# A change to a kernel

A Trainium2 kernel in Tile for eight cores. Each change is traced through the code before it is run; then its result is given, and at the end why.

## The inputs

From the reference program:

~~~python
kernel_name = 'mk_macaron_d1_jaxref_r2_6da5e8'
~~~

The reference program's inputs, by name, type and shape, before any split over the cores:

~~~text
L0_attn_x: bfloat16 [8, 1024, 512]
L0_attn_Wq: bfloat16 [512, 512]
L0_attn_bq: bfloat16 [512]
L0_attn_Wk: bfloat16 [512, 512]
L0_attn_bk: bfloat16 [512]
L0_attn_Wv: bfloat16 [512, 512]
L0_attn_bv: bfloat16 [512]
L0_attn_Wo: bfloat16 [512, 512]
L0_attn_bo: bfloat16 [512]
L0_ffn_w_router: bfloat16 [512, 32]
L0_ffn_w_gate: bfloat16 [32, 512, 512]
L0_ffn_w_up: bfloat16 [32, 512, 512]
L0_ffn_w_down: bfloat16 [32, 512, 512]
~~~

## The kernel

This version passes the check below. Parts that the changes do not touch are left out, as marked.

~~~python
import numpy as np
import concourse.bass as bass
import concourse.tile as tile
from concourse import mybir, replica_groups
from concourse.replica_groups import CoreAddress
F32 = mybir.dt.float32
F16 = mybir.dt.float16
BF16 = mybir.dt.bfloat16
I32 = mybir.dt.int32
U32 = mybir.dt.uint32
ALU = mybir.AluOpType
ACT = mybir.ActivationFunctionType
AX = mybir.AxisListType
GROUPS = [list(range(8))]
T, D, E, C = 8192, 512, 32, 320
MS = 108
CS = 3 * MS
EPS = 1e-5
# ... lines 19 to 25 left out
def _consts():
    p = np.arange(128)
    j = np.arange(8)
    c = np.arange(CS)
    slot = (c % MS) * 3 + c // MS
    slot = np.where(slot < C, slot, -1)
    e = np.arange(E)
    f32 = np.concatenate(
        [
            np.tile(e - 64.0, (128, 1)),
            np.tile((e % 4) * 8 * CS + (e // 4) * CS, (128, 1)),
        ],
# ... lines 38 to 44 stand in the diff
        [
            (p[:, None] < p[None, :]),
            np.ones((128, 128)),
            np.eye(128),
            np.tile(slot, (128, 1)),
            tid1,
            tid2,
            np.tile(e - 64.0, (128, 8)),
# ... lines 53 to 55 left out
    ).astype(np.float16)
    r, a = p[:32] // 4, p[:32] % 4
    s4 = (a[:, None] == np.arange(4)[None, :]).astype(np.float16)
    sel = np.concatenate([s4, s4 * (1024.0 * r[:, None])], 1).astype(np.float16)
    mask = np.repeat((np.arange(8)[None, :] < np.arange(8)[:, None])[:, :, None], 128, 2)
    inv = 1.0 / 10000.0 ** (np.arange(0, 32, 2, dtype=np.float32) / 32)
    fr = np.arange(1024, dtype=np.float32)[None, :] * inv[:, None]
    ang = np.tile(fr, (8, 1))
    rope = np.stack([np.cos(ang), np.sin(ang)], 1).astype(np.float16)
    return f32, f16, sel, mask.astype(np.float16), rope
def kernel(tc, ins, outs):
    nc = tc.nc
    from contextlib import ExitStack
    x_in = ins["L0_attn_x"]
    xflat = x_in.rearrange("b t d -> (b t) d") if hasattr(x_in, "rearrange") else x_in[:, :, :].rearrange("b t d -> (b t) d")
    out = outs[0]
    pid = nc.partition_id()
    cf32, cf16, csel, cmask, crope = _consts()
    import ml_dtypes
    with ExitStack() as st:
# ... lines 76 to 81 stand in the diff
                out=x0[:, 4 * h : 4 * h + 4, :],
                in_=x_in[bass.ds(pid, 1), 512 * h : 512 * h + 512, :].rearrange("b (j p) d -> p (b j) d", p=128),
            )
        kf16 = cp.tile([128, cf16.shape[1]], F16, name="kf16")
        nc.scalar.dma_start(out=kf16[:], in_=nc.inline_tensor(cf16, name="kf16c")[:, :])
        wr = cp.tile([128, 4, E], BF16, name="wr")
        nc.scalar.dma_start(out=wr[:], in_=ins["L0_ffn_w_router"][:, :].rearrange("(k p) e -> p k e", p=128))
        kf32 = cp.tile([128, 64], F32, name="kf32")
        nc.scalar.dma_start(out=kf32[:], in_=nc.inline_tensor(cf32, name="kf32c")[:, :])
        ksel = cp.tile([32, 8], F16, name="ksel")
        nc.scalar.dma_start(out=ksel[:], in_=nc.inline_tensor(csel, name="kselc")[:, :])
        kmask = cp.tile([8, 128], F16, name="kmask")
        nc.sync.dma_start(
            out=kmask[:],
            in_=nc.inline_tensor(cmask, name="kmaskc")[bass.ds(pid, 1), :, :].rearrange("b r p -> (b r) p"),
        )
        U, ones, ident = kf16[:, 0:128], kf16[:, 128:256], kf16[:, 256:384]
        slotc = kf16[:, 384 : 384 + CS]
        tids = [kf16[:, 384 + CS + 256 * i : 384 + CS + 256 * (i + 1)] for i in range(2)]
        o = 384 + CS + 512
        eio = kf16[:, o : o + 256].rearrange("p (j e) -> p j e", e=E)
        perm = kf16[:, o + 256 : o + 384]
        rbase = kf32[:, 32:64].unsqueeze(1).to_broadcast([128, 8, 32])
# ... lines 105 to 158 stand in the diff
                scalar1=-0.5,
                scalar2=1597463007.0,
# ... lines 161 to 173 stand in the diff
                    in0=src(i),
                    scalar1=mv[:rows, i, 0:1],
                    scalar2=y[:rows, i : i + 1],
# ... lines 177 to 182 stand in the diff
                for k in range(4):
                    nc.tensor.transpose(
                        pt[:, k, :rows], src[:rows, i, 128 * k : 128 * k + 128], ident[:rows, :rows]
                    )
                eng = nc.scalar.copy if i % 2 == 0 else nc.vector.tensor_copy
# ... lines 188 to 241 stand in the diff
                for s in range(1, 8):
                    nc.tensor.matmul(
                        prb[:, s * E : 256], lhsT=ones, rhs=OHf[:, : (8 - s) * E], start=False, stop=False
                    )
                nc.tensor.matmul(
                    pr,
                    lhsT=kmask[:],
                    rhs=call[:].unsqueeze(1).to_broadcast([8, 8, E]),
# ... lines 250 to 252 left out
                LT = sp.tile([128, 8, E], F16, name=f"LT{l}")
                nc.vector.tensor_tensor(
                    out=LT[:], in0=OH[:], in1=tids[l].rearrange("p (j e) -> p j e", e=E), op=ALU.mult
                )
                t2 = sp.tile([128, 8, E], F32, name=f"t2{l}")
                nc.vector.tensor_tensor(
                    out=t2[:], in0=pr.rearrange("p (j e) -> p j e", e=E), in1=OH[:], op=ALU.mult
                )
# ... lines 261 to 267 stand in the diff
                    )
                    nc.tensor.matmul(
                        ptab[0:32, 0:CS], lhsT=LT[:, j, :], rhs=OP[:, j, :], start=(j == 0), stop=(j == 7)
                    )
                tab = sp.tile([32, CS], F16, name=f"tab{l}")
                nc.vector.tensor_copy(out=tab[:], in_=ptab[0:32, 0:CS])
                tin = sp.tile([32, CS], F16, name=f"tin{l}")
                with tc.collective(replica_groups=GROUPS, shared_outs=[tin[:]], sems=1) as cc:
                    inc = cc.remote_dma_broadcast_einops(
                        tin[:], tab[:], remote_sem=cc.sems[0], rearrange="R (S a) f -> S (R a) f"
                    )
                    cc.wait_inc(cc.sems[0], inc, acquire=[tin[:]])
                ind = sp.tile([32, CS], F16, name=f"ind{l}")
                nc.vector.tensor_scalar(out=ind[:], in0=tin[:], scalar1=1.0, scalar2=None, op0=ALU.min)
                pib = bank("yp")
                pidx = pib[:, 0:12].rearrange("p (i a) -> p i a", a=4)
                for i in range(3):
                    cols = slice(i * MS, (i + 1) * MS)
                    nc.tensor.matmul(pidx[:MS, i, :], lhsT=tin[:, cols], rhs=ksel[:, 0:4], start=True, stop=False)
                    nc.tensor.matmul(pidx[:MS, i, :], lhsT=ind[:, cols], rhs=ksel[:, 4:8], start=False, stop=True)
                gi = sp.tile([128, 3, 4], I32, name=f"gi{l}")
                nc.vector.tensor_scalar(
                    out=gi[:MS], in0=pidx[:MS], scalar1=-1.0, scalar2=0.0, op0=ALU.add, op1=ALU.max
                )
# ... lines 292 to 304 stand in the diff
                gate = sp.tile([128, 8], F32, name=f"gate{l}")
                nc.vector.tensor_reduce(out=gate[:], in_=L[:], axis=AX.X, op=ALU.add)
                nc.vector.reciprocal(out=gate[:], in_=gate[:])
                acc = sp.tile([128, 8], F32, name=f"acc{l}")
                nc.vector.tensor_scalar(
                    out=acc[:], in0=pos[:], scalar1=float(C), scalar2=0.5, op0=ALU.is_lt, op1=ALU.mult
                )
                nc.vector.tensor_tensor(out=gate[:], in0=gate[:], in1=acc[:], op=ALU.mult)
                nc.vector.tensor_tensor(out=t2[:], in0=OH[:], in1=rbase, op=ALU.mult)
                rowf = sp.tile([128, 8], F32, name=f"rowf{l}")
                nc.vector.tensor_reduce(out=rowf[:], in_=t2[:], axis=AX.X, op=ALU.add)
                posc = sp.tile([128, 8], F32, name=f"posc{l}")
                nc.vector.tensor_scalar(
                    out=posc[:], in0=pos[:], scalar1=float(C - 1), scalar2=None, op0=ALU.min
                )
                nc.vector.tensor_tensor(out=rowf[:], in0=rowf[:], in1=posc[:], op=ALU.add)
                rowi = sp.tile([128, 8], I32, name=f"rowi{l}")
                nc.vector.tensor_copy(out=rowi[:], in_=rowf[:])
                yv = ytab[l][:, :].rearrange("(a r p i) d -> a r p (i d)", a=4, r=8, i=3)
# ... lines 324 to 332 stand in the diff
                    transpose_tiles(pp, xgn, 3, MS, xT, lambda i: MS * i)
                    hT = hp.tile([128, 4, CS], BF16, name="hT")
                    for mf in range(4):
                        gp = bank("gp")
                        up = bank("up")
                        for w, ps in ((wg, gp), (wu, up)):
                            for k in range(4):
                                nc.tensor.matmul(
                                    ps[:, 0:CS],
                                    lhsT=w[:, a, k, 128 * mf : 128 * mf + 128],
                                    rhs=xT[:, k, :],
                                    start=(k == 0),
                                    stop=(k == 3),
                                )
                        sg = hp.tile([128, CS], BF16, name="sg")
                        nc.scalar.activation(out=sg[:], in_=gp[:, 0:CS], func=ACT.Silu)
                        nc.vector.tensor_tensor(out=hT[:, mf, :], in0=up[:, 0:CS], in1=sg[:], op=ALU.mult)
                    yS = hp.tile([128, 3, D], BF16, name="yS")
# ... lines 351 to 357 stand in the diff
                                start=(k == 0),
# ... lines 359 to 371 stand in the diff
                        out=gy[:, j, :],
                        out_offset=None,
                        in_=ytab[l][:, :],
                        in_offset=bass.IndirectOffsetOnAxis(ap=rowi[:, j : j + 1], axis=0),
                    )
                    fin(j, gy, gate)
# ... lines 378 to 421 stand in the diff
                    for k in range(4):
                        nc.tensor.matmul(
                            pm[:],
                            lhsT=wT[n][:, k, 128 * g : 128 * g + 128],
                            rhs=xaT[:, k, cs],
                            start=(k == 0),
                            stop=(k == 3),
                        )
                    q0 = wk.tile([128, 512], F16, name="q0")
                    nc.scalar.activation(
                        out=q0[:], in_=pm[:], func=ACT.Identity, bias=bqkf[:, bi, g : g + 1], scale=1.0
                    )
                    pr = pp.tile([128, 512], F32, name="pr")
                    nc.tensor.matmul(pr[:], lhsT=perm, rhs=q0[:], start=True, stop=True)
                    ta = wk.tile([128, 512], F16, name="ta")
                    tb = wk.tile([128, 512], F16, name="tb")
                    nc.vector.tensor_tensor(out=ta[:], in0=q0[:], in1=cossin[:, 0, cs], op=ALU.mult)
                    nc.vector.tensor_tensor(out=tb[:], in0=pr[:], in1=cossin[:, 1, cs], op=ALU.mult)
                    nc.vector.tensor_tensor(out=dst[:, g, cs], in0=ta[:], in1=tb[:], op=ALU.add)
                for h in range(2):
                    qk("k", kT, 1, 0, h)
                for h in range(2):
                    qk("q", qT, 0, 0, h)
# ... lines 445 to 451 stand in the diff
                            rhs=kT[32 * hd : 32 * hd + 32, 0, 512 * h : 512 * h + 512],
                            start=True,
                            stop=True,
                            tile_position=(32 * hd, 0),
                        )
                        nc.vector.tensor_reduce(
                            out=mx[:, 2 * hd + h : 2 * hd + h + 1], in_=ps[:], axis=AX.X, op=ALU.max
                        )
                m4 = ap_.tile([128, 4], F32, name="m4")
                nc.vector.tensor_reduce(
                    out=m4[:], in_=mx[:].rearrange("p (a b) -> p a b", b=2), axis=AX.X, op=ALU.max
                )
                m1 = ap_.tile([128, 1], F32, name="m1")
# ... lines 465 to 491 stand in the diff
                    qc, g, kp = steps[n]
                    cs = slice(256 * qc, 256 * qc + 256)
                    sl = [pss.tile([128, 2, 2, 256], F32, name="s2") for _ in range(2)]
                    for kk in range(2):
                        kt = 2 * kp + kk
                        for hd in range(4):
                            r0 = 32 * hd
                            nc.tensor.matmul(
                                sl[hd // 2][:, hd % 2, kk, :],
                                lhsT=kT[r0 : r0 + 32, g, 128 * kt : 128 * kt + 128],
                                rhs=qT[r0 : r0 + 32, g, cs],
# ... lines 503 to 507 left out
                    for s in sl:
                        P = pP.tile([128, 2, 2, 256], BF16, name="P")
                        nc.scalar.activation(out=P[:], in_=s[:], func=ACT.Exp, bias=cneg[:, 0:1], scale=sc)
                        P_of[n].append(P)
                def accum(n):
                    qc, g, kp = steps[n]
                    cs = slice(256 * qc, 256 * qc + 256)
                    if kp == 0:
                        av_of[g] = psa.tile([128, 2, 256], F32, name="av")
                    av = av_of[g]
                    P = P_of.pop(n)
                    for w in range(2):
                        for kk in range(2):
                            kt = 2 * kp + kk
                            for hd in range(4):
                                r0 = 32 * hd
                                hc = 128 * g + r0
                                nc.tensor.matmul(
                                    av[r0 : r0 + 32, w, :],
                                    lhsT=v[:, kt, hc : hc + 32] if w == 0 else ones[:, 0:32],
                                    rhs=P[hd // 2][:, hd % 2, kk, :],
                                    start=(w == 0 and kt == 0),
                                    stop=(w == 1 and kt == 7),
# ... lines 531 to 573 stand in the diff
            return halves[h][:]
        node = lambda arm, r: replica_groups.logical_to_physical_core_id(
            arm.logical - arm.logical % 8 + r, arm.node_id_4
        )
        shared = [t[:] for t in lands + halves]
        with tc.collective(replica_groups=GROUPS, shared_outs=shared, sems=2) as cc:
            for arm in tc.SwitchCoreId([mybir.EngineType.Pool], n=128):
                r = arm.logical % 8
                masks = [replica_groups.get_dma_mask_from_physical(node(arm, s), node(arm, 0)) for s in range(8)]
                dst = CoreAddress.from_physical(node(arm, 0))
                if not r:
                    cc.wait_entry_barrier(synchronizes=shared)
                for h in range(2):
                    if r:
                        cc.remote_dma(
                            slot(r, h).rearrange("p j d -> p (j d)"),
                            fo[:, 4 * h : 4 * h + 4, :].rearrange("p j d -> p (j d)"),
                            remote_sem=cc.sems[h],
                            pid=dst.pnc,
                            routing_id=dst.rid,
                            dma_engine_mask=masks[r],
                        )
                    else:
                        cc.wait_inc(
                            cc.sems[h],
                            sum(bin(x).count("1") for x in masks[1:]),
                            acquire=[slot(s, h) for s in range(1, 8)],
                        )
        with tc.If(pid == 0):
            for h in range(2):
                for r in range(8):
                    src = fo[:, 4 * h : 4 * h + 4, :] if r == 0 else slot(r, h)
                    nc.sync.dma_start(
                        out=out[r, 512 * h : 512 * h + 512, :].rearrange("(j p) d -> p j d", p=128), in_=src
                    )
~~~

## The check

Each version is built for the chip and then run in the instruction-level simulator with its race detector on. The run must end, and the outputs must be finite and agree with the reference within bounds. A version can fail by a data race, a semaphore race, a deadlock, NaN or inf, wrong values, a read of memory that it has not written, or a refusal by the build. The simulator fills memory that was never written with NaN and refuses most reads of bytes that still belong to an earlier tile. Tile gives a tile its slot at its first write; tiles of one tag take their slots in the order in which the code first writes them, while other ready work may be reordered; a deadlock over slots is found when the kernel is built. The race detector takes semaphore waits and drains, with what follows from them, as order. Queue order serves between TensorE's matmuls and transposes, except in the row-tile case below; on another engine it does not order a compute instruction's write after an earlier compute instruction's read, whatever the distance. It also counts as data races, when nothing orders them, two engines on one PSUM bank and 32-partition quadrant, reads included; two matmuls from different row tiles of one tiling mode into one bank and quadrant; and two Pool instructions in which different Q7 cores both read or both write the same 16 partitions, the cores being counted from each operand's start partition. A wait on an engine's compute instruction covers its earlier compute instructions. Most reads of SBUF or PSUM bytes last written under another tensor's name are refused, padding included.

## Change 1, to the kernel above

~~~diff
--- before.py
+++ after.py
@@ -38,7 +38,7 @@
         1,
     ).astype(np.float32)
     tid1 = np.repeat(j[None, :] * 128 + p[:, None] + 1, E, axis=1)
-    tid2 = np.repeat(p[:, None] * 8 + j[None, :] + 1, E, axis=1)
+    tid2 = np.repeat((j // 2)[None, :] * 256 + p[:, None] * 2 + (j % 2)[None, :] + 1, E, axis=1)
     perm = np.where((p[None, :] % 32 < 16) & (p[:, None] == p[None, :] + 16), -1.0, 0.0)
     perm = perm + ((p[None, :] % 32 >= 16) & (p[:, None] == p[None, :] - 16))
     f16 = np.concatenate(
@@ -76,6 +76,8 @@
         cp = st.enter_context(tc.tile_pool(name="const", bufs=1))
         wp = st.enter_context(tc.tile_pool(name="wts", bufs=1))
         big = st.enter_context(tc.tile_pool(name="big", bufs=1))
+        xpool = st.enter_context(tc.tile_pool(name="xpool", bufs=1))
+        lnp = st.enter_context(tc.tile_pool(name="lnp", bufs=2))
         x0 = big.tile([128, 8, D], BF16, name="x0")
         for h in range(2):
             nc.sync.dma_start(
@@ -105,54 +107,80 @@
         wg = wp.tile([128, 4, 4, D], BF16, name="wg")
         wu = wp.tile([128, 4, 4, D], BF16, name="wu")
         wd = wp.tile([128, 4, 4, D], BF16, name="wd")
-        for a in range(4):
+        def load_expert(a, w, n):
+            nc.sync.dma_start(
+                out=w[:, a, :, :], in_=ins[f"L0_ffn_w_{n}"][a, :, :].rearrange("(k p) f -> p k f", p=128)
+            )
+        for a in range(2):
             for w, n in ((wg, "gate"), (wu, "up"), (wd, "down")):
+                load_expert(a, w, n)
+        wnat = xpool.tile([128, 4, 4, D], BF16, name="x2")
+        identb = cp.tile([128, 128], BF16, name="identb")
+        bqk = cp.tile([128, 2, 4], BF16, name="bqk")
+        brow = cp.tile([128, 2, D], BF16, name="brow")
+        cossin = cp.tile([128, 2, 1024], F16, name="cossin")
+        bqkf = cp.tile([128, 2, 4], F32, name="bqkf")
+        epst = cp.tile([128, 1], F32, name="epst")
+        nc.vector.memset(epst[:], EPS)
+        wT = {n: wp.tile([128, 4, D], BF16, name=f"wT{n}") for n in ("q", "k", "v", "o")}
+        def late_loads(after):
+            for a in range(2, 4):
+                for w, n in ((wg, "gate"), (wu, "up"), (wd, "down")):
+                    after(w[0:1, a, 0, 0:1])
+                    load_expert(a, w, n)
+            for i, n in enumerate(("q", "k", "v", "o")):
+                after(wnat[0:1, i, 0, 0:1])
                 nc.sync.dma_start(
-                    out=w[:, a, :, :], in_=ins[f"L0_ffn_w_{n}"][a, :, :].rearrange("(k p) f -> p k f", p=128)
-                )
-        wnat = {}
-        natpool = st.enter_context(tc.tile_pool(name="nat", bufs=1))
-        for n in ("q", "k", "v", "o"):
-            wnat[n] = natpool.tile([128, 4, D], BF16, name=f"wn{n}")
-            nc.sync.dma_start(out=wnat[n][:], in_=ins[f"L0_attn_W{n}"][:, :].rearrange("(k p) d -> p k d", p=128))
-        identb = cp.tile([128, 128], BF16, name="identb")
-        nc.sync.dma_start(
-            out=identb[:], in_=nc.inline_tensor(np.eye(128).astype(ml_dtypes.bfloat16), name="identbc")[:, :]
-        )
-        bqk = cp.tile([128, 2, 4], BF16, name="bqk")
-        nc.sync.dma_start(out=bqk[:, 0, :], in_=ins["L0_attn_bq"][:].rearrange("(k p) -> p k", p=128))
-        nc.sync.dma_start(out=bqk[:, 1, :], in_=ins["L0_attn_bk"][:].rearrange("(k p) -> p k", p=128))
-        brow = cp.tile([128, 2, D], BF16, name="brow")
-        nc.sync.dma_start(out=brow[:, 0, :], in_=ins["L0_attn_bv"][:].unsqueeze(0).to_broadcast([128, D]))
-        nc.sync.dma_start(out=brow[:, 1, :], in_=ins["L0_attn_bo"][:].unsqueeze(0).to_broadcast([128, D]))
-        cossin = cp.tile([128, 2, 1024], F16, name="cossin")
-        nc.sync.dma_start(out=cossin[:], in_=nc.inline_tensor(crope, name="ropec")[:, :, :])
-        bqkf = cp.tile([128, 2, 4], F32, name="bqkf")
-        wT = {n: wp.tile([128, 4, D], BF16, name=f"wT{n}") for n in ("q", "k", "v", "o")}
+                    out=wnat[:, i, :, :], in_=ins[f"L0_attn_W{n}"][:, :].rearrange("(k p) d -> p k d", p=128)
+                )
+            after(identb[0:1, 0:1])
+            nc.sync.dma_start(
+                out=identb[:], in_=nc.inline_tensor(np.eye(128).astype(ml_dtypes.bfloat16), name="identbc")[:, :]
+            )
+            after(cossin[0:1, 0, 0:1])
+            nc.sync.dma_start(out=cossin[:], in_=nc.inline_tensor(crope, name="ropec")[:, :, :])
+            after(brow[0:1, 0, 0:1])
+            nc.sync.dma_start(out=brow[:, 0, :], in_=ins["L0_attn_bv"][:].unsqueeze(0).to_broadcast([128, D]))
+            after(brow[0:1, 1, 0:1])
+            nc.sync.dma_start(out=brow[:, 1, :], in_=ins["L0_attn_bo"][:].unsqueeze(0).to_broadcast([128, D]))
+            for i, n in enumerate(("bq", "bk")):
+                after(bqk[0:1, i, 0:1])
+                nc.sync.dma_start(out=bqk[:, i, :], in_=ins[f"L0_attn_{n}"][:].rearrange("(k p) -> p k", p=128))
         def prep_weights(pp):
-            for i, n in enumerate(("q", "k", "v", "o")):
+            for i, n in enumerate(("v", "k", "q", "o")):
                 for kd in range(4):
                     pt = pp.tile([128, D], BF16, name="ptr")
                     for ko in range(4):
                         nc.tensor.transpose(
                             pt[:, 128 * ko : 128 * ko + 128],
-                            wnat[n][:, ko, 128 * kd : 128 * kd + 128],
+                            wnat[:, "qkvo".index(n), ko, 128 * kd : 128 * kd + 128],
                             identb[:],
                         )
                     eng = nc.vector.tensor_copy if kd % 2 else nc.scalar.copy
                     eng(out=wT[n][:, kd, :], in_=pt[:])
             nc.vector.tensor_copy(out=bqkf[:], in_=bqk[:])
-        def layernorm(sp, src, n, rows, dst, tagp):
-            st6 = sp.tile([128, n, 6], F32, name=f"st6{tagp}")
-            mv = sp.tile([128, n, 2], F32, name=f"mv{tagp}")
+        def stats(src, n, rows, tagp):
+            st6 = lnp.tile([128, n, 6], F32, name=f"st6{tagp}")
+            mv = lnp.tile([128, n, 2], F32, name=f"mv{tagp}")
             for i in range(n):
                 nc.vector.bn_stats(out=st6[:rows, i, :], in_=src(i))
             for i in range(n):
                 nc.vector.bn_aggr(out=mv[:rows, i, :], in_=st6[:rows, i, :])
-            v = sp.tile([128, n], F32, name=f"lv{tagp}")
-            y = sp.tile([128, n], F32, name=f"ly{tagp}")
-            t = sp.tile([128, n], F32, name=f"lt{tagp}")
+            return mv
+        def rstd_act(mv, n, rows, tagp):
+            y = lnp.tile([128, n], F32, name=f"ly{tagp}")
+            nc.scalar.activation(out=y[:rows], in_=mv[:rows, :, 1], func=ACT.Sqrt, bias=epst[:rows, 0:1], scale=1.0)
+            nc.vector.reciprocal(out=y[:rows], in_=y[:rows])
+            return y
+        def rstd_dve(mv, n, rows, tagp):
+            v = lnp.tile([128, n], F32, name=f"lv{tagp}")
+            y = lnp.tile([128, n], F32, name=f"ly{tagp}")
+            t = lnp.tile([128, n], F32, name=f"lt{tagp}")
+            w = lnp.tile([128, n], F32, name=f"lw{tagp}")
             nc.vector.tensor_scalar(out=v[:rows], in0=mv[:rows, :, 1], scalar1=EPS, scalar2=None, op0=ALU.add)
+            nc.vector.tensor_scalar(
+                out=w[:rows], in0=mv[:rows, :, 1], scalar1=EPS, scalar2=-0.5, op0=ALU.add, op1=ALU.mult
+            )
             nc.vector.tensor_scalar(
                 out=y[:rows].bitcast(I32),
                 in0=v[:rows].bitcast(I32),
@@ -161,13 +189,14 @@
                 op0=ALU.mult,
                 op1=ALU.add,
             )
-            nc.vector.tensor_scalar(out=v[:rows], in0=v[:rows], scalar1=-0.5, scalar2=None, op0=ALU.mult)
             for _ in range(3):
                 nc.vector.tensor_tensor(out=t[:rows], in0=y[:rows], in1=y[:rows], op=ALU.mult)
-                nc.vector.tensor_tensor(out=t[:rows], in0=t[:rows], in1=v[:rows], op=ALU.mult)
+                nc.vector.tensor_tensor(out=t[:rows], in0=t[:rows], in1=w[:rows], op=ALU.mult)
                 nc.vector.scalar_tensor_tensor(
                     out=y[:rows], in0=t[:rows], scalar=1.5, in1=y[:rows], op0=ALU.add, op1=ALU.mult
                 )
+            return y
+        def norm_dve(src, dst, n, rows, mv, y):
             for i in range(n):
                 nc.vector.tensor_scalar(
                     out=dst(i),
@@ -177,6 +206,19 @@
                     op0=ALU.subtract,
                     op1=ALU.mult,
                 )
+        def norm_act(src, dst, n, rows, mv, y, tagp):
+            nb = lnp.tile([128, n], F32, name=f"nb{tagp}")
+            nc.vector.scalar_tensor_tensor(
+                out=nb[:rows], in0=mv[:rows, :, 0], scalar=-1.0, in1=y[:rows], op0=ALU.mult, op1=ALU.mult
+            )
+            for i in range(n):
+                nc.scalar.activation(
+                    out=dst(i),
+                    in_=src(i),
+                    func=ACT.Identity,
+                    bias=nb[:rows, i : i + 1],
+                    scale=y[:rows, i : i + 1],
+                )
         def transpose_tiles(pp, src, n, rows, dst, col):
             for i in range(n):
                 pt = pp.tile([128, 4, 128], F16, name="ptr")
@@ -188,54 +230,49 @@
                 eng(out=dst[:, :, col(i) : col(i) + rows], in_=pt[:, :, :rows])
         ytab = [nc.dram_tensor(f"ytab{l}", [4 * 8 * CS, D], BF16) for l in range(2)]
         xall = nc.dram_tensor("xall", [T, D], F16)
-        def moe(l, xn, xnT, gather_src, fin, extra):
+        def route_a(l, sp, lg, cnt, flag):
+            m = sp.tile([128, 8], F32, name=f"mx{l}")
+            nc.vector.tensor_reduce(out=m[:], in_=lg, axis=AX.X, op=ALU.max)
+            mb = m[:].unsqueeze(2).to_broadcast([128, 8, E])
+            eq = sp.tile([128, 8, E], F16, name=f"eq{l}")
+            nc.vector.tensor_tensor(out=eq[:], in0=lg, in1=mb, op=ALU.is_equal)
+            t1 = sp.tile([128, 8, E], F16, name=f"t1{l}")
+            nc.vector.tensor_tensor(out=t1[:], in0=eq[:], in1=eio, op=ALU.mult)
+            idx = sp.tile([128, 8], F16, name=f"idx{l}")
+            nc.vector.tensor_reduce(out=idx[:], in_=t1[:], axis=AX.X, op=ALU.min)
+            OH = sp.tile([128, 8, E], F16, name=f"OH{l}")
+            nc.vector.tensor_tensor(
+                out=OH[:], in0=eio, in1=idx[:].unsqueeze(2).to_broadcast([128, 8, E]), op=ALU.is_equal
+            )
+            return m, OH
+        def counts(l, sp, OH, pc):
+            for j in range(8):
+                nc.tensor.matmul(
+                    pc[0:1, 0:E], lhsT=ones[:, 0:1], rhs=OH[:, j, :], start=(j == 0), stop=(j == 7)
+                )
+            cnt = sp.tile([1, E], F16, name=f"cnt{l}")
+            nc.vector.tensor_copy(out=cnt[:], in_=pc[0:1, 0:E])
+            call = sp.tile([8, E], F16, name=f"call{l}")
+            with tc.collective(replica_groups=GROUPS, shared_outs=[call[:]], sems=1) as cc:
+                inc = cc.remote_dma_broadcast_einops(
+                    call[:], cnt[:], remote_sem=cc.sems[0], repeat="R p f -> S (R p) f"
+                )
+                cc.wait_inc(cc.sems[0], inc, acquire=[call[:]])
+            return call
+        def moe(l, logits, gather_src, fin, extra, tail):
             with ExitStack() as ms:
                 sp = ms.enter_context(tc.tile_pool(name=f"m{l}", bufs=1))
                 hp = ms.enter_context(tc.tile_pool(name=f"h{l}", bufs=2))
-                pp = ms.enter_context(tc.tile_pool(name=f"mp{l}", bufs=2, space=bass.MemoryType.PSUM))
+                pp = ms.enter_context(
+                    tc.tile_pool(name=f"mp{l}", bufs=2, space=bass.MemoryType.PSUM, reuse_waits="tile")
+                )
                 def bank(name):
                     return pp.tile([128, 512], F32, name=name)
-                if xnT is None:
-                    xnT = sp.tile([128, 4, 1024], F16, name=f"xnT{l}")
-                    transpose_tiles(pp, xn, 8, 128, xnT, lambda i: 128 * i)
-                lgb = bank("gp")
-                lg = lgb[:, 0:256].rearrange("p (j e) -> p j e", e=E)
-                for j in range(8):
-                    for k in range(4):
-                        nc.tensor.matmul(
-                            lg[:, j, :],
-                            lhsT=xnT[:, k, 128 * j : 128 * j + 128],
-                            rhs=wr[:, k, :],
-                            start=(k == 0),
-                            stop=(k == 3),
-                        )
-                m = sp.tile([128, 8], F32, name=f"mx{l}")
-                nc.vector.tensor_reduce(out=m[:], in_=lg, axis=AX.X, op=ALU.max)
+                lg = logits(sp, pp, bank)
+                m, OH = route_a(l, sp, lg, None, None)
+                call = counts(l, sp, OH, bank("up"))
                 mb = m[:].unsqueeze(2).to_broadcast([128, 8, E])
-                eq = sp.tile([128, 8, E], F16, name=f"eq{l}")
-                nc.vector.tensor_tensor(out=eq[:], in0=lg, in1=mb, op=ALU.is_equal)
-                t1 = sp.tile([128, 8, E], F16, name=f"t1{l}")
-                nc.vector.tensor_tensor(out=t1[:], in0=eq[:], in1=eio, op=ALU.mult)
-                idx = sp.tile([128, 8], F16, name=f"idx{l}")
-                nc.vector.tensor_reduce(out=idx[:], in_=t1[:], axis=AX.X, op=ALU.min)
-                OH = sp.tile([128, 8, E], F16, name=f"OH{l}")
-                nc.vector.tensor_tensor(
-                    out=OH[:], in0=eio, in1=idx[:].unsqueeze(2).to_broadcast([128, 8, E]), op=ALU.is_equal
-                )
                 OHf = OH[:].rearrange("p j e -> p (j e)")
-                pc = bank("up")
-                for j in range(8):
-                    nc.tensor.matmul(
-                        pc[0:1, 0:E], lhsT=ones[:, 0:1], rhs=OH[:, j, :], start=(j == 0), stop=(j == 7)
-                    )
-                cnt = sp.tile([1, E], F16, name=f"cnt{l}")
-                nc.vector.tensor_copy(out=cnt[:], in_=pc[0:1, 0:E])
-                call = sp.tile([8, E], F16, name=f"call{l}")
-                with tc.collective(replica_groups=GROUPS, shared_outs=[call[:]], sems=1) as cc:
-                    inc = cc.remote_dma_broadcast_einops(
-                        call[:], cnt[:], remote_sem=cc.sems[0], repeat="R p f -> S (R p) f"
-                    )
-                    cc.wait_inc(cc.sems[0], inc, acquire=[call[:]])
                 prb = bank("yp")
                 pr = prb[:, 0:256]
                 nc.tensor.matmul(pr, lhsT=U, rhs=OHf, start=True, stop=False)
@@ -261,7 +298,7 @@
                 pos = sp.tile([128, 8], F32, name=f"pos{l}")
                 nc.vector.tensor_reduce(out=pos[:], in_=t2[:], axis=AX.X, op=ALU.add)
                 OP = sp.tile([128, 8, CS], F16, name=f"OP{l}")
-                ptab = bank("gp")
+                ptab = bank("up")
                 for j in range(8):
                     nc.vector.tensor_scalar(
                         out=OP[:, j, :], in0=slotc, scalar1=pos[:, j : j + 1], scalar2=None, op0=ALU.is_equal
@@ -292,13 +329,14 @@
                 xg = sp.tile([128, 12, D], gather_src.dtype, name=f"xg{l}")
                 for a in range(4):
                     for i in range(3):
-                        nc.gpsimd.indirect_dma_start(
+                        last = nc.gpsimd.indirect_dma_start(
                             out=xg[:MS, 3 * a + i, :],
                             out_offset=None,
                             in_=gather_src,
                             in_offset=bass.IndirectOffsetOnAxis(ap=gi[:MS, i, a : a + 1], axis=0),
                         )
-                extra(pp)
+                with tc.issue_after(last.ins):
+                    extra(pp, xg)
                 L = sp.tile([128, 8, E], F32, name=f"L{l}")
                 nc.vector.tensor_tensor(out=L[:], in0=lg, in1=mb, op=ALU.subtract)
                 nc.scalar.activation(out=L[:], in_=L[:], func=ACT.Exp)
@@ -324,9 +362,11 @@
                 for a in range(4):
                     if l == 0:
                         xgn = hp.tile([128, 3, D], F16, name="xgn")
-                        layernorm(
-                            hp, lambda i: xg[:MS, 3 * a + i, :], 3, MS, lambda i: xgn[:MS, i, :], "g"
-                        )
+                        src = lambda i: xg[:MS, 3 * a + i, :]
+                        dst = lambda i: xgn[:MS, i, :]
+                        mv = stats(src, 3, MS, "g")
+                        y = rstd_dve(mv, 3, MS, "g")
+                        norm_dve(src, dst, 3, MS, mv, y)
                     else:
                         xgn = xg[:, 3 * a : 3 * a + 3, :]
                     xT = hp.tile([128, 4, CS], F16, name="xT")
@@ -351,7 +391,7 @@
                     for i in range(3):
                         yp = bank("yp")
                         for k in range(4):
-                            nc.tensor.matmul(
+                            lastmm = nc.tensor.matmul(
                                 yp[:MS],
                                 lhsT=hT[:, k, i * MS : (i + 1) * MS],
                                 rhs=wd[:, a, k, :],
@@ -359,13 +399,15 @@
                                 stop=(k == 3),
                             )
                         eng = nc.vector.tensor_copy if i % 2 else nc.scalar.copy
-                        eng(out=yS[:MS, i, :], in_=yp[:MS])
+                        lastev = eng(out=yS[:MS, i, :], in_=yp[:MS])
                     ysrc = yS[:MS].rearrange("p i d -> p (i d)")
                     with tc.collective(replica_groups=GROUPS, shared_outs=[yv[a]], sems=1) as cc:
                         inc = cc.remote_dma_broadcast_einops(
                             yv[a], ysrc, remote_sem=cc.sems[0], repeat="R p f -> S R p f"
                         )
                         cc.wait_inc(cc.sems[0], inc, acquire=[yv[a]])
+                with tc.issue_after(lastmm.ins), tc.issue_after(lastev.ins):
+                    tail(pp)
                 gy = sp.tile([128, 8, D], BF16, name=f"gy{l}")
                 for j in range(8):
                     nc.gpsimd.indirect_dma_start(
@@ -378,44 +420,81 @@
         x1 = big.tile([128, 8, D], F32, name="x1")
         xn = big.tile([128, 8, D], F16, name="xn")
         xa = big.tile([128, 8, D], F16, name="xa")
-        with tc.tile_pool(name="ln0", bufs=1) as sp:
+        def logits0(sp, pp, bank):
             for h in range(2):
-                layernorm(sp, lambda i: x0[:, 4 * h + i, :], 4, 128, lambda i: xn[:, 4 * h + i, :], f"a{h}")
-        def fin_add(dst):
-            def fin(j, gy, gate):
-                nc.vector.scalar_tensor_tensor(
-                    out=dst[:, j, :],
-                    in0=gy[:, j, :],
-                    scalar=gate[:, j : j + 1],
-                    in1=x1[:, j, :],
-                    op0=ALU.mult,
-                    op1=ALU.add,
-                )
-            return fin
-        xh = big.tile([128, 8, D], F16, name="xh")
-        def extra1(pp):
-            nc.scalar.mul(out=xh[:].rearrange("p j d -> p (j d)"), in_=xn[:].rearrange("p j d -> p (j d)"), mul=0.5)
+                src = lambda i: x0[:, 4 * h + i, :]
+                dst = lambda i: xn[:, 4 * h + i, :]
+                mv = stats(src, 4, 128, f"a{h}")
+                y = rstd_act(mv, 4, 128, f"a{h}")
+                if h == 0:
+                    norm_act(src, dst, 4, 128, mv, y, "a")
+                else:
+                    norm_dve(src, dst, 4, 128, mv, y)
+            xnT = sp.tile([128, 4, 1024], F16, name="xnT")
+            lg = bank("gp")[:, 0:256].rearrange("p (j e) -> p j e", e=E)
+            transpose_tiles(pp, xn, 8, 128, xnT, lambda i: 128 * i)
             for j in range(8):
-                nc.gpsimd.tensor_tensor(out=x1[:, j, :], in0=xh[:, j, :], in1=x0[:, j, :], op=ALU.add)
+                for k in range(4):
+                    nc.tensor.matmul(
+                        lg[:, j, :],
+                        lhsT=xnT[:, k, 128 * j : 128 * j + 128],
+                        rhs=wr[:, k, :],
+                        start=(k == 0),
+                        stop=(k == 3),
+                    )
+            return lg
+        def add_half_norm(dst, src):
+            for j in range(8):
+                nc.gpsimd.scalar_tensor_tensor(
+                    out=dst[:, j, :], in0=xn[:, j, :], scalar=0.5, in1=src[:, j, :], op0=ALU.mult, op1=ALU.add
+                )
+        def extra0(pp, xg):
+            add_half_norm(x1, x0)
+            late_loads(lambda ap: nc.vector.tensor_copy(out=ap, in_=xg[0:1, 4, 0:1]))
+        def tail0(pp):
             prep_weights(pp)
-        moe(0, xn, None, xflat, fin_add(x1), extra1)
+            dummy = lnp.tile([128, 1], F32, name="dummy")
+            nc.scalar.activation(out=dummy[:], in_=epst[:], func=ACT.Sqrt)
+        def fin0(j, gy, gate):
+            nc.vector.scalar_tensor_tensor(
+                out=x1[:, j, :],
+                in0=gy[:, j, :],
+                scalar=gate[:, j : j + 1],
+                in1=x1[:, j, :],
+                op0=ALU.mult,
+                op1=ALU.add,
+            )
+            src = lambda i: x1[:, j, :]
+            mv = stats(src, 1, 128, "b")
+            y = rstd_act(mv, 1, 128, "b")
+            norm_act(src, lambda i: xa[:, j, :], 1, 128, mv, y, "b")
+        moe(0, logits0, xflat, fin0, extra0, tail0)
         PEO = {mybir.EngineType.PE, mybir.EngineType.Activation}
         sc = 1.0 / float(np.sqrt(32.0))
+        x2 = xpool.tile([128, 8, D], F32, name="x2")
+        lgS = big.tile([128, 8, E], F32, name="lgS")
         with ExitStack() as as_:
-            ap_ = as_.enter_context(tc.tile_pool(name="att", bufs=1))
-            wk = as_.enter_context(tc.tile_pool(name="attw", bufs=3))
-            for h in range(4):
-                layernorm(ap_, lambda i: x1[:, 2 * h + i, :], 2, 128, lambda i: xa[:, 2 * h + i, :], f"b{h}")
-            for j in range(8):
-                nc.gpsimd.tensor_tensor(out=x1[:, j, :], in0=x1[:, j, :], in1=brow[:, 1, :], op=ALU.add)
+            ap_ = as_.enter_context(tc.tile_pool(name="att", bufs=1, reuse_waits="tile"))
+            wk = as_.enter_context(tc.tile_pool(name="attw", bufs=3, reuse_waits="tile"))
             xaT = ap_.tile([128, 4, 1024], F16, name="xaT")
             qT = ap_.tile([128, 4, 1024], F16, name="qT")
             kT = ap_.tile([128, 4, 1024], F16, name="kT")
             v = ap_.tile([128, 8, D], F16, name="v")
             oT = ap_.tile([128, 4, 1024], F16, name="oT")
             cneg = ap_.tile([128, 1], F32, name="cneg")
-            with tc.tile_pool(name="pq1", bufs=2, space=bass.MemoryType.PSUM) as pp:
-                transpose_tiles(pp, xa, 8, 128, xaT, lambda i: 128 * i)
+            with tc.tile_pool(name="pq1", bufs=2, space=bass.MemoryType.PSUM, reuse_waits="tile") as pp:
+                for j in range(8):
+                    transpose_tiles(pp, xa[:, j : j + 1, :], 1, 128, xaT, lambda i: 128 * j)
+                    pm = pp.tile([128, 512], F32, name="pm")
+                    for k in range(4):
+                        nc.tensor.matmul(
+                            pm[:],
+                            lhsT=xaT[:, k, 128 * j : 128 * j + 128],
+                            rhs=wT["v"][:, k, :],
+                            start=(k == 0),
+                            stop=(k == 3),
+                        )
+                    nc.vector.tensor_tensor(out=v[:, j, :], in0=pm[:], in1=brow[:, 0, :], op=ALU.add)
                 def qk(n, dst, bi, g, h):
                     cs = slice(512 * h, 512 * h + 512)
                     pm = pp.tile([128, 512], F32, name="pm")
@@ -445,7 +524,7 @@
                 mx = ap_.tile([128, 8], F32, name="mx")
                 for hd in range(4):
                     for h in range(2):
-                        ps = pp.tile([128, 512], F32, name="pm")
+                        ps = pp.tile([128, 512], F32, name="smp")
                         nc.tensor.matmul(
                             ps[:],
                             lhsT=qT[32 * hd : 32 * hd + 32, 0, 0:1024:8],
@@ -465,27 +544,69 @@
                 nc.vector.tensor_reduce(out=m1[:], in_=m4[:], axis=AX.X, op=ALU.add)
                 m1h = ap_.tile([128, 1], F16, name="m1h")
                 nc.vector.tensor_scalar(out=m1h[:], in0=m1[:], scalar1=-sc / 512.0, scalar2=None, op0=ALU.mult)
-                pcn = pp.tile([128, 512], F32, name="pr")
+                pcn = pp.tile([128, 512], F32, name="smp")
                 nc.tensor.matmul(pcn[:, 0:1], lhsT=ones, rhs=m1h[:], start=True, stop=True)
                 nc.vector.tensor_copy(out=cneg[:], in_=pcn[:, 0:1])
-                for j in range(8):
-                    pm = pp.tile([128, 512], F32, name="pm")
-                    for k in range(4):
-                        nc.tensor.matmul(
-                            pm[:],
-                            lhsT=xaT[:, k, 128 * j : 128 * j + 128],
-                            rhs=wT["v"][:, k, :],
-                            start=(k == 0),
-                            stop=(k == 3),
-                        )
-                    nc.vector.tensor_tensor(out=v[:, j, :], in0=pm[:], in1=brow[:, 0, :], op=ALU.add)
                 for g in range(1, 4):
                     for n, dst, bi in (("k", kT, 1), ("q", qT, 0)):
                         for h in range(2):
                             qk(n, dst, bi, g, h)
-            with tc.tile_pool(name="ps1", bufs=3, space=bass.MemoryType.PSUM) as pss, tc.tile_pool(
-                name="ps2", bufs=2, space=bass.MemoryType.PSUM
-            ) as psa, tc.tile_pool(name="pP", bufs=6) as pP:
+                for j in range(8):
+                    nc.gpsimd.tensor_tensor(out=x1[:, j, :], in0=x1[:, j, :], in1=brow[:, 1, :], op=ALU.add)
+            xnT2 = ap_.tile([128, 4, 256], F16, name="xnT2")
+            smax = ap_.tile([128, 16], F32, name="smax")
+            smin = ap_.tile([128, 16], F32, name="smin")
+            def token_tail(psm, qc):
+                js = (2 * qc, 2 * qc + 1)
+                for j in js:
+                    po = psm.tile([128, D], F32, name="misc")
+                    for g in range(4):
+                        nc.tensor.matmul(
+                            po[:],
+                            lhsT=oT[:, g, 128 * j : 128 * j + 128],
+                            rhs=wT["o"][:, g, :],
+                            start=(g == 0),
+                            stop=(g == 3),
+                        )
+                        yield
+                    nc.vector.tensor_tensor(out=x2[:, j, :], in0=x1[:, j, :], in1=po[:], op=ALU.add)
+                src = lambda i: x2[:, js[i], :]
+                mv = stats(src, 2, 128, "c")
+                y = rstd_dve(mv, 2, 128, "c")
+                norm_dve(src, lambda i: xn[:, js[i], :], 2, 128, mv, y)
+                with tc.collective(replica_groups=GROUPS, shared_outs=[xav[qc]], sems=1) as cc:
+                    inc = cc.remote_dma_broadcast_einops(
+                        xav[qc],
+                        xn[:, js[0] : js[1] + 1, :].rearrange("p j d -> p (j d)"),
+                        remote_sem=cc.sems[0],
+                        repeat="R p f -> S R p f",
+                    )
+                    cc.wait_inc(cc.sems[0], inc, acquire=[xav[qc]])
+                for _ in range(3):
+                    yield
+                for i, j in enumerate(js):
+                    pt = psm.tile([128, 4, 128], F16, name="misc")
+                    for k in range(4):
+                        nc.tensor.transpose(pt[:, k, :], xn[:, j, 128 * k : 128 * k + 128], ident)
+                    nc.vector.tensor_copy(out=xnT2[:, :, 128 * i : 128 * i + 128], in_=pt[:])
+                    yield
+                yield
+                pl = psm.tile([128, 2, E], F32, name="misc")
+                for i, j in enumerate(js):
+                    for k in range(4):
+                        nc.tensor.matmul(
+                            pl[:, i, :],
+                            lhsT=xnT2[:, k, 128 * i : 128 * i + 128],
+                            rhs=wr[:, k, :],
+                            start=(k == 0),
+                            stop=(k == 3),
+                        )
+                nc.vector.tensor_copy(out=lgS[:, js[0] : js[1] + 1, :], in_=pl[:])
+                yield
+            xav = xall[:, :].rearrange("(r q p j) d -> q r p (j d)", r=8, q=4, p=128)
+            with tc.tile_pool(name="ps1", bufs=3, space=bass.MemoryType.PSUM, reuse_waits="tile") as pss, tc.tile_pool(
+                name="ps2", bufs=1, space=bass.MemoryType.PSUM, reuse_waits="tile"
+            ) as psa, tc.tile_pool(name="pP", bufs=6, reuse_waits="tile") as pP:
                 steps = [(qc, g, kp) for qc in range(4) for g in range(4) for kp in range(4)]
                 P_of, av_of = {}, {}
                 def scores(n):
@@ -531,43 +652,53 @@
                                     tile_position=(0, r0),
                                 )
                     if kp == 3:
+                        avs = wk.tile([128, 2, 256], F32, name="avs")
+                        nc.vector.tensor_copy(out=avs[:], in_=av[:])
                         rc = wk.tile([128, 256], F32, name="rc")
-                        nc.vector.reciprocal(out=rc[:], in_=av[:, 1, :])
-                        nc.vector.tensor_tensor(out=oT[:, g, cs], in0=av[:, 0, :], in1=rc[:], op=ALU.mult)
+                        nc.vector.reciprocal(out=rc[:], in_=avs[:, 1, :])
+                        nc.vector.tensor_tensor(out=oT[:, g, cs], in0=avs[:, 0, :], in1=rc[:], op=ALU.mult)
+                        u = 4 * qc + g
+                        nc.vector.tensor_reduce(
+                            out=smax[:, u : u + 1], in_=avs[:, 1, :], axis=AX.X, op=ALU.max
+                        )
+                        nc.vector.tensor_reduce(
+                            out=smin[:, u : u + 1], in_=avs[:, 1, :], axis=AX.X, op=ALU.min
+                        )
                 with tc.manual_schedule(engines=PEO):
+                    filler, wait = iter(()), 0
                     scores(0)
                     for n in range(len(steps)):
                         if n + 1 < len(steps):
                             scores(n + 1)
                         accum(n)
-            with tc.tile_pool(name="po", bufs=3, space=bass.MemoryType.PSUM) as pp:
-                for h in range(2):
-                    for j in range(4 * h, 4 * h + 4):
-                        po = pp.tile([128, D], F32, name="po")
-                        for g in range(4):
-                            nc.tensor.matmul(
-                                po[:],
-                                lhsT=oT[:, g, 128 * j : 128 * j + 128],
-                                rhs=wT["o"][:, g, :],
-                                start=(g == 0),
-                                stop=(g == 3),
-                            )
-                        nc.vector.tensor_tensor(out=x1[:, j, :], in0=x1[:, j, :], in1=po[:], op=ALU.add)
-                    layernorm(ap_, lambda i: x1[:, 4 * h + i, :], 4, 128, lambda i: xn[:, 4 * h + i, :], f"c{h}")
-        def extra2(pp):
-            nc.scalar.mul(out=xh[:].rearrange("p j d -> p (j d)"), in_=xn[:].rearrange("p j d -> p (j d)"), mul=0.5)
-            for j in range(8):
-                nc.gpsimd.tensor_tensor(out=x1[:, j, :], in0=xh[:, j, :], in1=x1[:, j, :], op=ALU.add)
-        xav = xall[:, :].rearrange("(r p j) d -> r p (j d)", r=8, p=128)
-        with tc.collective(replica_groups=GROUPS, shared_outs=[xav], sems=1) as cc:
-            inc = cc.remote_dma_broadcast_einops(
-                xav, xn[:].rearrange("p j d -> p (j d)"), remote_sem=cc.sems[0], repeat="R p f -> S R p f"
-            )
-            cc.wait_inc(cc.sems[0], inc, acquire=[xav])
+                        if wait:
+                            wait -= 1
+                        else:
+                            next(filler, None)
+                        if n % 16 == 15:
+                            filler, wait = token_tail(psa, n // 16), 2
+                    for _ in filler:
+                        pass
         fo = big.tile([128, 8, D], BF16, name="x0")
-        moe(1, xn, None, xall[:, :], fin_add(fo), extra2)
+        def fin1(j, gy, gate):
+            nc.vector.scalar_tensor_tensor(
+                out=fo[:, j, :],
+                in0=gy[:, j, :],
+                scalar=gate[:, j : j + 1],
+                in1=x2[:, j, :],
+                op0=ALU.mult,
+                op1=ALU.add,
+            )
+        moe(
+            1,
+            lambda sp, pp, bank: lgS[:],
+            xall[:, :],
+            fin1,
+            lambda pp, xg: add_half_norm(x2, x2),
+            lambda pp: None,
+        )
         lands = [wp.tile([128, 2, 8, D], BF16, name=n) for n in ("wg", "wu", "wd")]
-        halves = [natpool.tile([128, 4, D], BF16, name=f"wn{n}") for n in ("q", "k")]
+        halves = [wp.tile([128, 4, D], BF16, name=f"wT{n}") for n in ("q", "k")]
         def slot(r, h):
             if r < 7:
                 return lands[(r - 1) // 2][:, (r - 1) % 2, 4 * h : 4 * h + 4, :]
~~~

### Trace

1. The diff, hunk by hunk.
 - `tid2`: new row numbers for `xall`.
 - Pools `xpool` (bufs 1) and `lnp` (bufs 2) are added.
 - `late_loads`: the a=2,3 experts, `wnat` (tag `x2`), `identb`, `cossin`, `brow` and `bqk` load behind one-element copies from `xg`.
 - `layernorm` is split into `stats`, `rstd_act`, `rstd_dve`, `norm_dve` and `norm_act`.
 - `moe` is split into `route_a` and `counts`. `ptab` moves to tag `up`. `extra` and `tail` run under `issue_after`.
 - `logits0`, `add_half_norm` on Pool and `fin0` are added; `xh` is gone.
 - Attention: `v` is computed early, tag `smp` is new, and `token_tail` is a generator using tag `misc`. `avs`, `smax`, `smin`, `x2` and `lgS` are new. `ps2` goes to bufs=1.
 - The step loop drives `filler`. `xall` is broadcast in four parts.
 - `fin1` reads `x2`, and moe 1 takes its logits from `lgS[:]`. `halves` move to tags `wTq` and `wTk`.

2. Row numbering. `xav` is `"(r q p j) d -> q r p (j d)"` with q=4, p=128, so its inner j is 2. Core row = 256q + 2p + j. `tid2` gives `(j // 2)*256 + p*2 + j % 2 + 1`. For j=5, p=3: 512 + 6 + 1 + 1 = 520, and the `xav` row is 519, with the table's +1 removed by `scalar1=-1.0`. The two agree, and values up to 1024 are exact in fp16.

3. Late loads. Is `xg[0:1, 4, 0:1]` written before the copies read it? Slice 4 is a=1, i=1, filled by a gather traced earlier. Each DMA overwrites the byte that the copy wrote, a write after write that Tile tracks. `wnat` and `x2` share a 16384-byte slot; the last reads of `wnat` are the transposes in `prep_weights`, traced in `tail0` before the first write of `x2`. No cycle forms: the a=0,1 experts and the gathers do not need the late loads.

4. PSUM in moe. Tags `gp`, `up`, `yp` and `ptr` at one bank and two slots each take eight banks. `lg` of layer 0 holds one `gp` slot until the `L` subtraction, traced before the experts, so the experts' second `gp` can follow. `ptab` takes the second `up` slot. This closes.

5. PSUM in attention. In `pq1`, tags `ptr`, `pm`, `pr` and `smp` times two are eight banks. Later, `s2` is 4096 bytes, two banks, times three = 6; `av` is 1 and `misc` is 1, total 8. With one `av` slot, the next group's first matmul waits for `avs`, a VectorE copy that depends only on earlier matmuls. No cycle.

6. SBUF at attention, per partition with 32-byte padding.
 - Constants about 10528, `wp` 65536, `big` 8192+16384+8192+8192+1024 = 41984, `xpool` 16384, `lnp` about 1984: subtotal 136416.
 - `att`: 40960 + 2048 + about 288 = 43296, giving 179712.
 - `attw`: 3 × (1024·4 + 2048) = 18432, giving 198144.
 - `pP`: 6 × 2048 = 12288, giving 210432.
 The Trainium skill's SBUF page gives about 208 KiB usable, 212992 bytes. It fits by about 2560 bytes on the printed tiles.

7. Operands. `add_half_norm` runs on Pool with SBUF operands only, which respects the rule that GpSimd cannot touch PSUM. `epst` is written by `nc.vector.memset(epst[:], EPS)` before any Sqrt reads it. The Pool in-place update of `x2` is elementwise on the same partitions.

8. `token_tail` and who writes `lgS`. The only writer is `nc.vector.tensor_copy(out=lgS[:, js[0] : js[1] + 1, :], in_=pl[:])`, near the generator's end. Is it reached for every qc? The yields before it:
 - the `po` loop, 2 × 4 = 8 (yields 1 to 8);
 - `for _ in range(3): yield` (9 to 11);
 - the transpose loop, one per j (12, 13);
 - the bare `yield` (14).
 The `pl` matmuls and the `lgS` copy run on the 15th advance, ending at yield 15.

9. The driver, by hand. At n=15, `filler` is empty, then `filler, wait = token_tail(psa, 0), 2`.
 - n=16: wait is 2, becomes 1, no advance.
 - n=17: wait is 1, becomes 0, no advance.
 - n=18: advance 1, first `po` matmul. n=25: advance 8. n=26: advance 9, which adds into `x2`, normalizes and broadcasts `xav[0]`.
 - n=29, 30: advances 12 and 13, the transposes.
 - n=31: advance 14 stops at the bare `yield`. Then `n % 16 == 15` holds and `filler` is replaced by `token_tail(psa, 1)`.
 The qc=0 generator is dropped with its 15th advance never made.

10. Does anything resume it? `for _ in filler: pass` stands after the loop and drains only the generator bound last, made at n=63, which is qc=3. The qc=1 generator gets n=34 to 47, 14 advances, and is dropped at n=47. The qc=2 generator gets n=50 to 63, again 14, and is dropped at n=63. So only `lgS[:, 6:8, :]` is written; `lgS[:, 0:6, :]` has no writer on any schedule.

11. The reader. `lambda sp, pp, bank: lgS[:]` feeds `route_a`, whose `tensor_reduce(out=m[:], in_=lg, axis=AX.X, op=ALU.max)` reads all eight j. The slot belongs to `lgS` alone in `big`; no other tile in the printed code has that tag. Three quarters of the bytes were never written, so the read meets unwritten memory, NaN in the simulator. The equality compare and the `L` subtraction read the same bytes.

12. Remaining places. The broadcasts of `xav[0..3]` come at advance 9, so all four run. `x2` is complete for the same reason. `smax` and `smin` have no reader. `fin1` adds `x2` after the Pool update, which matches 0.5·xn + residual. `halves` have the 4096-byte size of `wTq` and `wTk`, whose last reads are in `qk`.

13. Weighing. The space margin is thin but positive, and the orderings examined closed. The dropped fifteenth advance is fixed by Python control flow when the kernel is traced, independent of any schedule. The forecast is that the version fails at the second routing, by reading six of eight column blocks of `lgS` that were never written. NaN downstream would be the same fault seen later; the unwritten read comes first.

Verdict before the run: it reads memory that it has not written, or goes out of bounds (chance of passing: 3 in 100).

### Result

The version was refused by the build.

~~~text
ValueError: I-396: Engine Pool is invalid for TensorScalarPtr instruction. Must be DVE. A scalar_tensor_tensor runs only on the Vector engine (DVE), and the compiler refuses the program. Use nc.vector.scalar_tensor_tensor
~~~

## Trying a fix

The build refuses `TensorScalarPtr` on Pool: `scalar_tensor_tensor` runs only on DVE. Its one Pool use is `nc.gpsimd.scalar_tensor_tensor` in `add_half_norm`, which `extra0` and the `extra` of layer 1 call. The change set this off by folding the multiply by 0.5 into the former Pool `tensor_tensor`. Both callers need an engine that has the fused form, so one edit to VectorE keeps the fusion and the absence of `xh`; the other printed Pool computations are plain `tensor_tensor`. The refusal came before any run and leaves the fault of steps 9 and 10 standing. A repair must also let each generator reach its `lgS` copy, for example by giving it its fifteenth advance before `filler` is rebound. Draining it there, rather than changing `wait`, keeps the spacing and holds for any number of yields.

~~~diff
--- before.py
+++ after.py
@@ -446,5 +446,5 @@
         def add_half_norm(dst, src):
             for j in range(8):
-                nc.gpsimd.scalar_tensor_tensor(
+                nc.vector.scalar_tensor_tensor(
                     out=dst[:, j, :], in0=xn[:, j, :], scalar=0.5, in1=src[:, j, :], op0=ALU.mult, op1=ALU.add
                 )
@@ -677,4 +677,6 @@
                             next(filler, None)
                         if n % 16 == 15:
+                            for _ in filler:
+                                pass
                             filler, wait = token_tail(psa, n // 16), 2
                     for _ in filler:
~~~

VectorE accepts the fused form, and Tile orders its in-place update of `x2` by the tiles. At n=31, 47 and 63 the drain makes the fifteenth advance, so `lgS` gets all eight blocks; at n=15 it meets an empty iterator. No tile is added. `issue_after(last.ins)` no longer binds the half-norm adds, which only loosens the order. The risk is a fault that the early refusal hid, in the thin SBUF margin or in collectives inside `manual_schedule`; passing is still likelier than not. Chance of passing: 66 in 100.

The patched version passed the check.

The run confirms that the patched version builds and passes; it was not run on a chip. Neither hunk was tested alone, so the need for the drain rests on the count of yields. The patch cures both faults. It gives up having the half-norm add on Pool beside VectorE work, and, for qc 0 to 2, the fifteenth advance's spacing from the fourteenth; "keeps the spacing" in the try holds for the first fourteen advances only. A scaling on ScalarE with a Pool `tensor_tensor`, or a start value of 1 for `wait`, would also serve.

## Why change 1 failed

The deciding rule comes from the build's message: Pool does not take the fused operation at all, wherever its operands lie. Before the change the removed `extra1` and `extra2` kept clear of it, with `nc.scalar.mul` for the scaling and a plain Pool `tensor_tensor` for the add. The GPSIMD page of the Trainium skill describes such an add on that engine.

On a chip. The build refuses this version, so no program exists and nothing reaches a chip.

The trace in hindsight. Step 7 went wrong. It called `add_half_norm` legal because its operands are in SBUF and the update is elementwise; it never asked whether Pool has a scalar_tensor_tensor. The removed lines gave the hint, and the printed scalar_tensor_tensor calls elsewhere use `nc.vector`. The GPSIMD page names `tensor_tensor`, `memset`, `tensor_copy` and `iota` for that engine. That is a warning; the outright rule stands in the message.

Steps 8 to 11 recount correctly. The refusal comes earlier, so no run shows that fault, and the forecast and verdict of step 13 named the wrong failure. The patched version does not have it: the drain before `filler` is rebound finishes the generators of qc 0 to 2, and the loop after the steps finishes qc 3.

Step 6 finds a thin margin on the printed tiles. The patch adds no tile, and the patched version passed.

To carry over. When a change fuses two instructions into one on another engine, or fuses them on the engine of one of the two, check that the engine accepts that instruction at all, besides checking where its operands lie. In this toolchain scalar_tensor_tensor is refused on Pool.
